# A change to a kernel

A Trainium2 kernel in raw Bass. Each change is traced through the code before it is run; then its result is given, and at the end why.

## The inputs

From the reference program:

~~~python
kernel_name = 'mk_conv_preact_d1_conv_nchw768_fd60a1'
_drawn_inputs = setup_inputs
def setup_inputs(seed: int = 0):
    np.random.seed(seed)
    _w = jnp.asarray
    def _rec_inputs():
        import jax
        import jax.numpy as jnp
        _gk = jax.random.key(seed)
        x = -0.0001538 + 1 * jax.random.normal(jax.random.fold_in(_gk, 1), (8, 768, 32, 32), jnp.float32)
        return x
    x = _rec_inputs()
    def _L0_conv_setup():
        import jax, jax.numpy as jnp
        import numpy as np
        N_HEADS = 12
        D_EMBED = 768
        D_HEAD = D_EMBED // N_HEADS
        key = jax.random.key(seed)
        k1, k2, k3, k4, k5 = jax.random.split(key, 5)
        b, c, h, w = (8, D_EMBED, 32, 32)
        scale = 1.0 / np.sqrt(D_EMBED)
        return {'x': jax.random.normal(k1, (b, c, h, w), dtype=jnp.float32), 'in_proj_w': jax.random.normal(k2, (3 * D_EMBED, D_EMBED), dtype=jnp.float32) * scale, 'in_proj_b': jax.random.normal(k3, (3 * D_EMBED,), dtype=jnp.float32) * 0.02, 'out_proj_w': jax.random.normal(k4, (D_EMBED, D_EMBED), dtype=jnp.float32) * scale, 'out_proj_b': jax.random.normal(k5, (D_EMBED,), dtype=jnp.float32) * 0.02}
    _L0_conv_all = _L0_conv_setup()
    _L0_conv_in = {k: v for k, v in _L0_conv_all.items() if k in ('in_proj_w', 'in_proj_b', 'out_proj_w', 'out_proj_b', )}
    del _L0_conv_all
    return {
        "x": x,
        "L0_conv_in_proj_w": _L0_conv_in["in_proj_w"],
        "L0_conv_in_proj_b": _L0_conv_in["in_proj_b"],
        "L0_conv_out_proj_w": _L0_conv_in["out_proj_w"],
        "L0_conv_out_proj_b": _L0_conv_in["out_proj_b"],
    }
def setup_inputs(seed=0):
    import zlib
    import numpy as np
    out = dict(_drawn_inputs(seed))
    spreads = {}
    factors = {'L0_conv_in_proj_b': 2.841, 'L0_conv_out_proj_b': 2.783}
    for name, (base, spread) in spreads.items():
        noise = np.random.default_rng([zlib.crc32(name.encode()), seed]).standard_normal(out[name].shape)
        drawn = base * np.exp(spread * noise) if base else spread * noise
        out[name] = jnp.asarray(drawn.astype(out[name].dtype))
    for name, factor in factors.items():
        out[name] = (out[name] * factor).astype(out[name].dtype)
    return out
~~~

## The kernel

This version passes the check below. Parts that the changes do not touch are left out, as marked.

~~~python
from contextlib import ExitStack
import concourse.bass as bass
from concourse import mybir
F32 = mybir.dt.float32
F32R = mybir.dt.float32r
ALU = mybir.AluOpType
ACT = mybir.ActivationFunctionType
AX_X = mybir.AxisListType.X
P = 128
HALF = 512
D = 64
GROUPS = 32
GN_EPS = 1e-5
SCALE = 0.125
def conv_attention_kernel(nc, x, w_all, b_qkv, b_out, group_mean, out):
    B, C, S = x.shape
    CT = C // P
    PAIRS = C // P
    KT = S // P
    NH = S // HALF
    STEPS = 2 * KT
    N = B * PAIRS
    HEADS = 2 * N
    TILES = N * STEPS
    UNIT = CT * P
    LAG = 2
    PARTS = PAIRS - 2
    PART = CT * NH // PARTS
    STAT_STEPS = (0, 1, 5)
    MAXES = {2: (0,), 3: (1, 2), 4: (3, 4), 5: (5, 6), 6: (7,)}
    OUTS = CT * NH
    PH = 3
    CONSTS = 16 * (1 + 3 * PAIRS)
    assert S == NH * HALF and NH == 2 and D * 2 == P and CT == 6 and PART == len(STAT_STEPS) and KT * P == S
    w_hi_dram = nc.dram_tensor("w_hi_scratch", [PAIRS * 3, P, UNIT], F32, kind="Internal").ap()
    w_lo_dram = nc.dram_tensor("w_lo_scratch", [PAIRS * 3, P, UNIT], F32, kind="Internal").ap()
    wo_hi_dram = nc.dram_tensor("wo_hi_scratch", [CT, P, PAIRS, P], F32, kind="Internal").ap()
    wo_lo_dram = nc.dram_tensor("wo_lo_scratch", [CT, P, PAIRS, P], F32, kind="Internal").ap()
    o_dram = nc.dram_tensor("o_scratch", [N, NH, 2, P, HALF], F32, kind="Internal").ap()
    inv_dram = nc.dram_tensor("inv_scratch", [2, S], F32, kind="Internal").ap()
    x_dram = x.rearrange("b (p j) s -> b p j s", j=CT)
    out_dram = out.rearrange("b (p j) s -> b p j s", j=CT)
    def half_of(i):
        return slice(i * HALF, (i + 1) * HALF)
# ... lines 45 to 57 left out
    bank_of = {c: (0, 1, 0, 1, 1)[k] for k, c in enumerate(chains[0:5])}
    ends = {c: -1 for c in chains[0:5]}
# ... lines 60 to 64 left out
    nth = {}
    for kind in ("qk", "v", "out"):
        nth.update({c: k + 1 for k, c in enumerate([c for c in chains if c[0] == kind])})
    def out_chain(b, c):
        return ("out", b, *divmod(c, CT))
# ... lines 70 to 80 left out
    def turn_step(n):
        return 14 if n % PAIRS == PAIRS - 1 else 6
# ... lines 83 to 87 left out
    UNIT_STEPS = {4: lambda n: ("qk", n + 1, 0), 7: lambda n: ("wo", n, 0), 11: lambda n: ("qk", n + 1, 1),
                  13: lambda n: ("v", n + 2, 0)}
    def unit_of(s):
        n, g = divmod(s, STEPS)
        return unit_no.get(UNIT_STEPS[g](n)) if g in UNIT_STEPS and n < PAIRS else None
    def added(s):
        return s // KT * (KT - 1) + s % KT if s >= 0 else 0
    with ExitStack() as ctx:
        def sb(name, shape, dt=F32):
            return ctx.enter_context(nc.sbuf_tensor(name, shape, dt))
        def ps(name, shape):
            return ctx.enter_context(nc.psum_tensor(name, shape, F32))
        def sem(name):
            return ctx.enter_context(nc.semaphore(name))
# ... lines 102 to 107 left out
        qa = sb("qa", [P, 2, S], F32R)
        ka = sb("ka", [P, 2, S], F32R)
        qb = sb("qb", [P, 2, S], F32R)
        kb = sb("kb", [P, 2, S], F32R)
        v = sb("v", [P, 2, KT, 2, P], F32R)
        work = sb("work", [P, CT, S])
        p_f = work[:, 0:2, :]
        v_t = work[:, 2, :]
        o_n = work[:, 3, :].rearrange("p (i s) -> p i s", i=NH)
        rcp = work[:, 4, :].rearrange("p (i s) -> p i s", i=NH)
        xr = work[:, 5, :].rearrange("p (i s) -> p i s", i=2)
        ph = sb("ph", [P, PH, S], F32R)
# ... lines 120 to 125 left out
        inv_row = sb("inv_row", [KT, P])
# ... lines 127 to 131 left out
        ball = sb("ball", [P, 3 * PAIRS])
# ... lines 133 to 143 left out
        ps_m = ps("ps_m", [P, S])
        ps_o = ps("ps_o", [P, S])
        ps_c = [ps(f"ps_c{i}", [P, HALF]) for i in range(2)]
# ... lines 147 to 152 left out
        w_stored = {name: sem(f"w_stored_{name}") for name in ("qk", "v", "wo")}
# ... lines 154 to 169 left out
        inv_out = sem("inv_out")
        rcp_in = sem("rcp_in")
# ... lines 172 to 178 left out
        x_hi = sem("x_hi")
        x_lo = sem("x_lo")
        chain_done = sem("chain_done")
        qk_read = sem("qk_read")
        v_read = sem("v_read")
        qk_hi = sem("qk_hi")
        qk_dup = sem("qk_dup")
        v_turned = sem("v_turned")
        v_hi = sem("v_hi")
        v_lo = sem("v_lo")
        max_ready = sem("max_ready")
        max_done = sem("max_done")
        scores = sem("scores")
        p_exp = sem("p_exp")
        p_hi = sem("p_hi")
        p_lo = sem("p_lo")
        p_sum = sem("p_sum")
        pv = sem("pv")
        den_turned = sem("den_turned")
        den_done = sem("den_done")
        inv_turned = sem("inv_turned")
        inv_copied = sem("inv_copied")
        den_inv = sem("den_inv")
        bot = sem("bot")
        o_added = sem("o_added")
        o_norm = sem("o_norm")
# ... lines 205 to 207 left out
        block = ctx.enter_context(nc.Block())
        def wait(eng, s, value):
            if value > 0:
                eng.wait_ge(s, value)
        def raw_unit(u):
            return xs[:, u % 2, 0:UNIT] if u < 4 else work[:, 5, 0:UNIT]
        def unit_tiles(u):
            return {"qk": wqk, "v": w2, "wo": w1}[units[u][0]]
        def unit_free(eng, u):
            name, n, h = units[u]
            before = [k for k in range(u) if units[k][0] == name]
            if before:
                eng.wait_ge(w_stored[name], 32 * len(before))
                if name == "qk":
                    eng.wait_ge(chain_done, number["qk", n - 1 + h, 1 - h, 1] + 1)
                elif name == "v":
                    eng.wait_ge(chain_done, number["v", n - 1, 0, 1] + 1)
        def in_unit(t, x):
            return t.rearrange("p (j t d) -> p j t d", t=2, d=D)[:, :, x, :]
        def flat(t):
            return t[:].rearrange("p j n -> p (j n)")
        def x_slot(b, j):
            return xs[:, j % 3, :] if b else work[:, j, :]
# ... lines 231 to 238 left out
        def turn_bank(n, i):
            return ps_o[:, half_of(i)] if n == 0 else ps_c[0][:]
        def w2_no(use):
            return w2_loads.index(use)
        @block.sync
        def _(sp):
            def load_slot(b, j):
                sp.dma_start(xs[:, j % 3, :], x_dram[b, :, j, :]).then_inc(xs_in[j % 3], 16)
            def load_raw(u):
                name, n, h = units[u]
                first = {"qk": h, "v": 2, "wo": 3}[name] * UNIT
                sp.dma_start(raw_unit(u), w_all[n][:, first:first + UNIT]).then_inc(w_raw_in[u % 2], 16)
            def store_unit(u):
                name, n, h = units[u]
                sp.wait_ge(w_lo_done, u + 1)
                for t, d, do in zip(unit_tiles(u), (w_hi_dram, w_lo_dram), (wo_hi_dram, wo_lo_dram)):
                    dst = do[:, :, n, :].rearrange("j p n -> p j n") if name == "wo" else d[
                        3 * n + (2 if name == "v" else h)].rearrange("p (j n) -> p j n", j=CT)
                    sp.dma_start(dst, t[:].bitcast(F32)).then_inc(w_stored[name], 16)
            def next_unit(u):
                store_unit(u)
                if u + 1 < len(units):
                    load_raw(u + 1)
            def load_unit(tiles, u, done):
                for t, d in zip(tiles, (w_hi_dram, w_lo_dram)):
                    sp.dma_start(t[:].bitcast(F32), d[u].rearrange("p (j n) -> p j n", j=CT)).then_inc(done, 16)
            def load_out_unit(tiles, j, done):
                for t, d in zip(tiles, (wo_hi_dram, wo_lo_dram)):
                    sp.dma_start(t[:].bitcast(F32), d[j]).then_inc(done, 16)
            def turn_max(hd):
                sp.wait_ge(max_copied, hd + 1)
                sp.dma_start(qb[D:D + 1, hd % 2, :].bitcast(F32).rearrange("o (t p) -> o t p", p=P), max_row[:].bitcast(F32)).then_inc(max_in, 16)
            def spread_rcp(hd):
                sp.wait_ge(inv_copied, hd + 1)
                sp.dma_start(inv_dram[hd % 2].rearrange("(t p) -> t p", p=P), inv_row[:]).then_inc(inv_out, 16)
                sp.wait_ge(inv_out, 16 * (hd + 1))
                row = inv_dram[hd % 2:hd % 2 + 1, :].broadcast_to([D, S])
                first = D * (hd % 2)
                sp.dma_start(rcp[first:first + D, :, :].rearrange("p i s -> p (i s)"), row).then_inc(rcp_in, 16)
            def load_residual(e, o):
                b, half, j = o[1:]
                wait(sp, stored[e], 16 * ((nth[o] - 1) // 2))
                sp.dma_start(xr[:, e, :], x_dram[b, :, j, half_of(half)]).then_inc(xr_in[e], 16)
            def spill(n, i):
                sp.wait_ge(o_hi, NH * n + i + 1)
                sp.wait_ge(o_lo, NH * n + i + 1)
                for k, t in enumerate((oh, ol)):
                    sp.dma_start(o_dram[n, i, k], t[:].bitcast(F32)).then_inc(o_spilled, 16)
            def load_o(b, half, pairs, tiles, done):
                for k, t in enumerate(tiles):
                    src = o_dram[b * PAIRS + pairs.start:b * PAIRS + pairs.stop, half, k]
                    sp.dma_start(t[:, pairs, :].bitcast(F32), src.rearrange("k p s -> p k s")).then_inc(done, 16)
            def store(e, o):
                b, half, j = o[1:]
                sp.wait_ge(y_done, nth[o])
                sp.dma_start(out_dram[b, :, j, half_of(half)], xr[:, e, :]).then_inc(stored[e], 16)
# ... lines 295 to 311 left out
            for n in range(N):
# ... lines 313 to 378 left out
                if PAIRS <= n + 1 < N:
                    sp.wait_ge(chain_done, number["qk", n + 1, 0, 1] + 1)
                    load_unit(wqk, 3 * ((n + 1) % PAIRS) + 1, wqk_in)
                if n + 1 < PAIRS:
# ... lines 383 to 407 left out
            for e in range(2):
                sp.wait_ge(stored[e], 16 * (B - 1) * OUTS // 2)
            sp.wait_ge(p_lo, TILES)
            sp.wait_ge(p_sum, added(TILES - 1))
            for j in range(CT):
                sp.dma_start(spare[CT + j], x_dram[B - 1, :, j, half_of(1)]).then_inc(tail_x_in[1], 16)
            for c in range(OUTS):
                half, j = divmod(c, CT)
                o = out_chain(B - 1, c)
                sp.wait_ge(y_done, nth[o])
                sp.dma_start(out_dram[B - 1, :, j, half_of(half)], spare[c]).then_inc(stored[c % 2], 16)
            for e in range(2):
                sp.wait_ge(stored[e], 16 * (B * OUTS // 2))
        @block.gpsimd
        def _(pool):
            def rstd(b):
                pool.wait_ge(gn_step, b * 4 + 4)
                nc.gpsimd.tensor_tensor(g_rstd[:], g_var[:], minus_half[:], ALU.pow).then_inc(gn_rstd, 1)
            nc.gpsimd.memset(ident[:], 0.0).then_inc(consts_set, 1)
            pool.wait_ge(consts_set, 1)
            nc.gpsimd.affine_select(out=ident[:], in_=ident[:], compare_op=ALU.not_equal, fill=1.0, base=0,
                                    pattern=[[-1, P]], channel_multiplier=1).then_inc(consts_set, 1)
            pool.wait_ge(consts_set, 2)
            nc.gpsimd.memset(minus_half[:], -0.5).then_inc(consts_set, 1)
            pool.wait_ge(consts_set, 3)
            nc.gpsimd.memset(kb[D:D + 1, :, :].bitcast(F32), 1.0).then_inc(consts_set, 1)
            pool.wait_ge(consts_set, 4)
            rstd(0)
            pool.wait_ge(gn_rstd, 1)
            pool.wait_ge(consts_in, CONSTS)
            q_bias = ball[0:D, :].rearrange("p (k u) -> p k u", u=3)[:, :, 0:2]
            nc.gpsimd.tensor_scalar(q_bias, q_bias, SCALE, None, ALU.mult).then_inc(consts_set, 1)
            def duplicate(c):
                name, n, h, i = c
                k = 2 * (nth[c] - 1)
                pool.wait_ge(qk_hi, k + 2)
                nc.gpsimd.tensor_copy(qa[D:P, h, half_of(i)], qa[0:D, h, half_of(i)]).then_inc(qk_dup, 1)
                pool.wait_ge(qk_dup, k + 1)
                nc.gpsimd.tensor_copy(kb[0:D, h, half_of(i)], ka[D:P, h, half_of(i)]).then_inc(qk_dup, 1)
                pool.wait_ge(qk_dup, k + 2)
            def normalise(hd):
                pool.wait_ge(rcp_in, 16 * hd)
                pool.wait_ge(o_added, hd)
                pool.wait_ge(p_lo, min(KT * hd + 4, TILES))
                first = D * ((hd - 1) % 2)
                rows = o_n[first:first + D, :, :].rearrange("p i s -> p (i s)")
                nc.gpsimd.tensor_tensor(rows, rows, rcp[first:first + D, :, :].rearrange("p i s -> p (i s)"), ALU.mult).then_inc(o_norm, 1)
            def o_low(n, i, high, low):
                pool.wait_ge(o_hi, NH * n + i + 1)
                nc.gpsimd.tensor_tensor(low, o_n[:, i, :], high.bitcast(F32), ALU.subtract).then_inc(o_lo, 1)
            for c in chains[0:2]:
                duplicate(c)
            for s in range(TILES):
                n, g = divmod(s, STEPS)
                b, pair = divmod(n, PAIRS)
                if g % 2 == 0:
                    c = slots[n][g // 2 - 1] if g else slots[n - 1][7] if n else chains[4]
                    if c and c[0] == "qk":
                        wait(pool, p_lo, s)
                        wait(pool, o_norm, s // KT - 1)
                        wait(pool, o_lo, NH * (n - 1) + (2 if g > 8 else 1 if g > 6 else 0))
                        duplicate(c)
                if n and g in (6, 8):
                    o_low(n - 1, g // 8, oh[:], ol[:])
                if s // KT and s % KT == 4:
                    normalise(s // KT)
                    pool.wait_ge(o_norm, s // KT)
                pool.wait_ge(p_hi, s + 1)
                pool.wait_ge(p_sum, added(s))
                wait(pool, pv, s - 1)
                nc.gpsimd.tensor_tensor(pl[:, s % 2, :], p_f[:, s % 2, :], ph[:, s % PH, :].bitcast(F32), ALU.subtract).then_inc(p_lo, 1)
                if b + 1 < B and pair == PARTS and g == 10:
                    rstd(b + 1)
                    pool.wait_ge(gn_rstd, b + 2)
            normalise(HEADS)
            for i in range(NH):
                if i == 0:
                    pool.wait_ge(o_norm, HEADS)
                o_low(N - 1, i, tail_last[0][:, i, :], tail_last[1][:, i, :])
        @block.scalar
        def _(act):
            def split_high(u):
                act.wait_ge(w_raw_in[u % 2], 16 * (u // 2 + 1))
                unit_free(act, u)
                high, raw = flat(unit_tiles(u)[0]), raw_unit(u)
                if units[u][0] == "qk":
                    nc.scalar.activation(in_unit(high, 0), in_unit(raw, 0), ACT.Copy, scale=SCALE)
                    nc.scalar.activation(in_unit(high, 1), in_unit(raw, 1), ACT.Copy).then_inc(w_hi_done, 1)
                else:
                    nc.scalar.activation(high, raw, ACT.Copy).then_inc(w_hi_done, 1)
            def centre(b, j):
                act.wait_ge(mean_read, b + 1)
                if b:
                    act.wait_ge(xs_in[j % 3], 16 * (2 * (b - 1) + j // 3 + 1))
                nc.scalar.activation(x_slot(b, j), x_slot(b, j), ACT.Identity, bias=g_nmean[:]).then_inc(x_cent, 1)
            def normalise_hi(b, j):
                act.wait_ge(gn_rstd, b + 1)
                if b:
                    act.wait_ge(x_cent, CT // 2 + (b - 1) * CT + j + 1)
                    act.wait_ge(chain_done, number["qk", b * PAIRS - 1, 1, 1] + 1)
                elif j % 2:
                    act.wait_ge(x_cent_odd, j // 2 + 1)
                else:
                    act.wait_ge(x_cent, j // 2 + 1)
                nc.scalar.activation(xh[:, j, :], x_slot(b, j), ACT.Copy, scale=g_rstd[:]).then_inc(x_hi, 1)
            def read_chain(c):
                name, n, h, i = c
                if name == "qk":
                    act.wait_ge(chain_done, number[c] + 1)
                    bank = ps_c[bank_of[c]]
                    col = 3 * (n % PAIRS) + h
                    for rows, dst in ((slice(0, D), qa), (slice(D, P), ka)):
                        nc.scalar.activation(dst[rows, h, half_of(i)], bank[rows, :], ACT.Identity,
                                             bias=ball[rows, col:col + 1]).then_inc(qk_hi, 1)
                elif name == "v":
                    act.wait_ge(chain_done, number[c] + 1)
                    if i == 0:
                        wait(act, v_turned, NH * n)
                    bank = ps_c[bank_of[c]]
                    col = 3 * (n % PAIRS) + 2
                    nc.scalar.activation(v_t[:, half_of(i)], bank[:], ACT.Identity, bias=ball[:, col:col + 1]).then_inc(v_read, 1)
            def v_high(n, i):
                act.wait_ge(v_turned, NH * n + i + 1)
                wait(act, pv, STEPS * (n - 1))
                nc.scalar.activation(v[:, n % 2, i * KT // 2:(i + 1) * KT // 2, :, 0:D],
                                     turn_bank(n, i).rearrange("p (t h d) -> p t h d", h=2, d=D), ACT.Copy).then_inc(v_hi, 1)
            def o_high(n, i, high):
                act.wait_ge(o_norm, 2 * n + 2)
                if n < N - 1:
                    wait(act, o_spilled, 32 * (NH * n + i))
                nc.scalar.activation(high, o_n[:, i, :], ACT.Copy).then_inc(o_hi, 1)
            split_high(0)
            split_high(1)
            for j in range(0, CT, 2):
                centre(0, j)
            for j in range(CT):
                normalise_hi(0, j)
            act.wait_ge(consts_in, CONSTS)
            act.wait_ge(consts_set, 5)
            for c in chains[0:2]:
                read_chain(c)
# ... lines 549 to 554 left out
            for s in range(TILES + 2):
# ... lines 556 to 565 left out
                        read_chain(c)
                if s < TILES:
                    act.wait_ge(scores, s + 1)
                    wait(act, p_lo, s - 1)
                    wait(act, p_sum, added(s - 1 if s % KT == 2 else s - 2))
                    nc.scalar.activation(p_f[:, s % 2, :], ps_s[:], ACT.Exp).then_inc(p_exp, 1)
                    act.wait_ge(p_exp, s + 1)
                    wait(act, pv, s - 2)
                    nc.scalar.activation(ph[:, s % PH, :], p_f[:, s % 2, :], ACT.Copy).then_inc(p_hi, 1)
                if hd and t == 1:
                    first = D * ((hd - 1) % 2)
                    act.wait_ge(pv, s - 1)
                    if first == 0:
                        wait(act, o_lo, NH * (hd // 2))
                    nc.scalar.activation(o_n[first:first + D, :, :].rearrange("p i s -> p (i s)"), ps_o[D - first:P - first, :],
                                         ACT.Copy).then_inc(bot, 1)
                if s < TILES and n and g in (5, 7):
                    o_high(n - 1, g // 7, oh[:])
                if s < TILES and b + 1 < B and pair == PAIRS - 1:
                    if 1 <= g < 1 + CT:
                        normalise_hi(b + 1, g - 1)
                    if g < CT:
                        centre(b + 1, g)
# ... lines 589 to 593 left out
        def _(dve):
            def statistics(b, c, src):
                return nc.vector.bn_stats(st[:, c, :], src)
            def average(b):
                dve.wait_ge(stats_done, CT + b * PARTS)
                nc.vector.bn_aggr(mv[:], st[:]).then_inc(gn_step, 1)
            def read_mean(b):
                dve.wait_ge(mean_ready, 2 * b + 1)
                nc.vector.tensor_scalar(g_nmean[:], ps_m[:, HALF:HALF + 1], -1.0, None, ALU.mult).then_inc(mean_read, 1)
                dve.wait_ge(mean_read, b + 1)
                nc.vector.tensor_tensor(g_diff[:], mv[:, 0:1], g_nmean[:], ALU.add).then_inc(gn_step, 1)
                dve.wait_ge(gn_step, 4 * b + 2)
                nc.vector.scalar_tensor_tensor(g_sq[:], g_diff[:], g_diff[:], mv[:, 1:2], ALU.mult, ALU.add).then_inc(gn_step, 1)
            def read_var(b):
                dve.wait_ge(mean_ready, 2 * b + 2)
                nc.vector.tensor_scalar(g_var[:], ps_m[:, HALF:HALF + 1], GN_EPS, None, ALU.add).then_inc(gn_step, 1)
            def normalise_lo(b, j):
                dve.wait_ge(x_hi, b * CT + j + 1)
                nc.vector.scalar_tensor_tensor(xl[:, j, :], x_slot(b, j), g_rstd[:], xh[:, j, :].bitcast(F32),
                                               ALU.mult, ALU.subtract).then_inc(x_lo, 1)
            def read_chain(c):
                name, n, h, i = c
                bank = ps_c[bank_of[c]]
                if name == "qk":
                    col = 3 * (n % PAIRS) + h
                    dve.wait_ge(qk_hi, 2 * nth[c] - 1)
                    nc.vector.scalar_tensor_tensor(qb[0:D, h, half_of(i)], bank[0:D, :], ball[0:D, col:col + 1],
                                                   qa[0:D, h, half_of(i)].bitcast(F32), ALU.add, ALU.subtract)
                    dve.wait_ge(qk_hi, 2 * nth[c])
                    nc.vector.scalar_tensor_tensor(ka[0:D, h, half_of(i)], bank[D:P, :], ball[D:P, col:col + 1],
                                                   ka[D:P, h, half_of(i)].bitcast(F32), ALU.add, ALU.subtract).then_inc(qk_read, 1)
                elif name == "out":
                    e, j = (nth[c] - 1) % 2, i
                    dve.wait_ge(xr_in[e], 16 * ((nth[c] - 1) // 2 + 1))
                    dve.wait_ge(chain_done, number[c] + 1)
                    nc.vector.scalar_tensor_tensor(xr[:, e, :], bank[:], bout[:, j:j + 1], xr[:, e, :],
                                                   ALU.add, ALU.add).then_inc(y_done, 1)
            def v_low(n, i):
                dve.wait_ge(v_hi, NH * n + i + 1)
                part = v[:, n % 2, i * KT // 2:(i + 1) * KT // 2, :, :]
                nc.vector.tensor_tensor(part[:, :, :, D:P], turn_bank(n, i).rearrange("p (t h d) -> p t h d", h=2, d=D),
                                        part[:, :, :, 0:D].bitcast(F32), ALU.subtract).then_inc(v_lo, 1)
            def split_low(u):
                dve.wait_ge(w_hi_done, u + 1)
                (high, low), raw = [flat(t) for t in unit_tiles(u)], raw_unit(u)
                high = high.bitcast(F32)
                if units[u][0] == "qk":
                    nc.vector.scalar_tensor_tensor(in_unit(low, 0), in_unit(raw, 0), SCALE, in_unit(high, 0), ALU.mult, ALU.subtract)
                    nc.vector.tensor_tensor(in_unit(low, 1), in_unit(raw, 1), in_unit(high, 1), ALU.subtract).then_inc(w_lo_done, 1)
                else:
                    nc.vector.tensor_tensor(low, raw, high, ALU.subtract).then_inc(w_lo_done, 1)
            def maximum(hd, m, bank):
                dve.wait_ge(max_ready, KT * hd + m + 1)
                nc.vector.tensor_reduce(nmx[:, hd % 2, m:m + 1], bank[:], AX_X, ALU.max, negate=True).then_inc(max_done, 1)
            def copy_maxima(hd):
                dve.wait_ge(max_turned, hd + 1)
                nc.vector.tensor_copy(max_row[:], ps_m[0:KT, 0:P]).then_inc(max_copied, 1)
            for j in range(CT):
                dve.wait_ge(x0_in[j], 16)
                for k in range(NH):
                    last = statistics(0, j * NH + k, x_slot(0, j)[:, half_of(k)])
# ... lines 655 to 658 left out
            for j in range(1, CT, 2):
                nc.vector.tensor_scalar(x_slot(0, j), x_slot(0, j), g_nmean[:], None, ALU.add).then_inc(x_cent_odd, 1)
            split_low(0)
            for j in range(CT):
                normalise_lo(0, j)
            split_low(1)
            dve.wait_ge(consts_in, CONSTS)
            dve.wait_ge(consts_set, 5)
            for c in chains[0:2]:
                read_chain(c)
            for m in range(2):
                maximum(0, m, (ps_m, ps_s)[m % 2])
            for i in range(NH):
                v_low(0, i)
            split_low(2)
            for m in range(2, KT):
                maximum(0, m, (ps_m, ps_s)[m % 2])
            copy_maxima(0)
            split_low(3)
            for s in range(TILES + 3):
# ... lines 679 to 681 left out
                last = n < N and b + 1 < B and pair == PAIRS - 1
                if hd and t == 1:
                    dve.wait_ge(den_turned, hd)
                    nc.vector.tensor_reduce(den[:], ps_m[:].rearrange("p (t k) -> p t k", k=P), AX_X, ALU.add).then_inc(den_done, 1)
                    dve.wait_ge(den_done, hd)
                    nc.vector.reciprocal(dinv[:], den[:]).then_inc(den_inv, 1)
                if hd and t == 2:
                    dve.wait_ge(inv_turned, hd)
                    nc.vector.tensor_copy(inv_row[:], ps_m[0:KT, 0:P]).then_inc(inv_copied, 1)
                if t == 7 and hd + 1 < HEADS:
                    copy_maxima(hd + 1)
                for i in range(NH):
                    m, at = divmod(s - 1 - i, STEPS)
                    if m >= 0 and m + 1 < N and at == turn_step(m):
                        v_low(m + 1, i)
                if last and 2 <= g < 2 + CT:
                    normalise_lo(b + 1, g - 2)
                if b + 1 < B and pair == PARTS and g == 8:
                    read_mean(b + 1)
                if b + 1 < B and pair == PARTS and g == 10:
                    read_var(b + 1)
                if g % 2 == 0 and s < TILES:
                    c = slots[n][g // 2 - 1] if g else slots[n - 1][7] if n else chains[4]
                    if c:
                        read_chain(c)
                maxes = MAXES.get(t, ()) if hd + 1 < HEADS else ()
                if maxes:
                    maximum(hd + 1, maxes[0], ps_m)
                if s < TILES and t:
                    dve.wait_ge(p_exp, s + 1)
                    if t == 1:
                        wait(dve, den_turned, hd)
                    else:
                        dve.wait_ge(p_sum, added(s) - 1)
                    nc.vector.tensor_tensor(sums[:], p_f[:, (s - 1) % 2, :] if t == 1 else sums[:], p_f[:, s % 2, :],
                                            ALU.add).then_inc(p_sum, 1)
                if len(maxes) > 1:
                    maximum(hd + 1, maxes[1], ps_m)
                first = D * ((hd - 1) % 2)
                o_rows = o_n[first:first + D, :, :].rearrange("p i s -> p (i s)")
                if hd and t == 1:
                    dve.wait_ge(bot, hd)
                    nc.vector.tensor_tensor(o_rows, ps_o[first:first + D, :], o_rows, ALU.add).then_inc(o_added, 1)
                if s < TILES and unit_of(s) is not None:
                    split_low(unit_of(s))
                if s < TILES and b + 1 < B and 1 <= pair <= PARTS and g in STAT_STEPS:
                    k = STAT_STEPS.index(g)
                    if k == 0:
                        dve.wait_ge(part_in, (b * PARTS + pair) * 16)
                    done = statistics(b + 1, (pair - 1) * PART + k, xs[:].rearrange("p r s -> p (r s)")[:, half_of(k)])
                    if k == PART - 1:
# ... lines 733 to 735 left out
            for c in range(OUTS):
                half, j = divmod(c, CT)
                o = out_chain(B - 1, c)
                dve.wait_ge(tail_x_in[half], 16 * CT)
                dve.wait_ge(chain_done, number[o] + 1)
                nc.vector.scalar_tensor_tensor(spare[c], tail_bank[j], bout[:, j:j + 1], spare[c],
                                               ALU.add, ALU.add).then_inc(y_done, 1)
        @block.tensor
        def _(pe):
            pe.wait_ge(gmean_in, 16)
            def mean(b, i):
                pe.wait_ge(gn_step, 4 * b + 1 + 2 * i)
                nc.tensor.matmul(ps_m[:, HALF:HALF + 1], gmean[:], mv[:, 0:1] if i == 0 else g_sq[:],
                                 start=True, stop=True).then_inc(mean_ready, 1)
            def chain_read(c):
                s, per = {"qk": (qk_read, 1), "v": (v_read, 1), "out": (y_done, 1)}[c[0]]
                pe.wait_ge(s, nth[c] * per)
            def bank_free(c):
                before = [a for a in chains[max(0, number[c] - 9):number[c]] if bank_of[a] == bank_of[c]]
                if before:
                    chain_read(before[-1])
            def run_chain(c, js):
                name, n, h, i = c
                bank = ps_c[bank_of[c]]
                if js.start == 0:
                    bank_free(c)
                if name in ("qk", "v"):
                    w = wqk if name == "qk" else w2
                    if i == 0 and js.start == 0:
                        if n < PAIRS:
                            pe.wait_ge(w_lo_done, unit_no[name, n, h] + 1)
                        elif name == "qk":
                            pe.wait_ge(wqk_in, 32 * (2 * (n - PAIRS) + h + 1))
# ... lines 769 to 776 left out
                else:
                    b, half, j_out = c[1:]
                    w = (w1, w2)[(nth[c] - 1) % 2]
                    if js.start == 0:
                        if (nth[c] - 1) % 2 == 0:
                            pe.wait_ge(w1_in, 32 * ((nth[c] - 1) // 2 + 1))
                        else:
                            pe.wait_ge(w2_in, 32 * (w2_no(c) + 1))
# ... lines 785 to 793 left out
                                                    stop=(j == CT - 1 and k == 2))
                if js.stop == CT:
                    last.then_inc(chain_done, 1)
            def max_tile(hd, m, bank):
                n, h = divmod(hd, 2)
                if m == 0:
                    pe.wait_ge(qk_read, nth["qk", n, h, 1])
                    pe.wait_ge(qk_dup, 2 * nth["qk", n, h, 1])
                for i in range(NH):
                    last = nc.tensor.matmul(bank[:, half_of(i)], qa[:, h, m * P:(m + 1) * P], ka[:, h, half_of(i)], start=True, stop=True)
                last.then_inc(max_ready, 1)
            def next_max(hd, m):
                if m == 0:
                    wait(pe, inv_copied, hd - 1)
                pe.wait_ge(max_done, KT * hd + m)
                max_tile(hd, m, ps_m)
            def turn_max(hd):
                pe.wait_ge(max_done, KT * (hd + 1))
                nc.tensor.transpose(ps_m[0:KT, 0:P], nmx[:, hd % 2, :], ident[:]).then_inc(max_turned, 1)
            def turn_v(n, i):
                pe.wait_ge(v_read, nth["v", n, 0, NH - 1])
                bank = turn_bank(n, i)
                for k in range(KT // 2):
                    at = i * HALF + k * P
                    last = nc.tensor.transpose(bank[:, k * P:(k + 1) * P], v_t[:, at:at + P], ident[:])
                last.then_inc(v_turned, 1)
            def values(u):
                n, h, t = u // STEPS, u // KT % 2, u % KT
                pe.wait_ge(p_hi, u + 1)
                if t == 0:
                    wait(pe, o_added, u // KT)
                    if h == 0:
                        pe.wait_ge(v_lo, NH * (n + 1))
                for i in range(NH):
                    nc.tensor.matmul(ps_o[:, half_of(i)], v[:, n % 2, t, h, :], ph[:, u % PH, half_of(i)], start=(t == 0), stop=False)
                pe.wait_ge(p_lo, u + 1)
                for i in range(NH):
                    last = nc.tensor.matmul(ps_o[:, half_of(i)], v[:, n % 2, t, h, :], pl[:, u % 2, half_of(i)], start=False,
                                            stop=(t == KT - 1))
                last.then_inc(pv, 1)
            def tail_part(c, ks):
                half, j = divmod(c, CT)
                w, (o_h, o_l) = tail_w[j], tail_o[half]
                for k in ks:
                    h, l = (o_h[:, k, :], o_l[:, k, :]) if k < PAIRS - 1 else [t[:, half, :] for t in tail_last]
                    for m, (ww, oo) in enumerate(((w[0], h), (w[0], l), (w[1], h))):
                        last = nc.tensor.matmul(tail_bank[j], ww[:, k, :], oo, start=(k == 0 and m == 0),
                                                stop=(k == PAIRS - 1 and m == 2))
                if ks.stop == PAIRS:
                    last.then_inc(chain_done, 1)
# ... lines 844 to 848 left out
            for m in range(KT):
                wait(pe, max_done, m - 1)
                max_tile(0, m, (ps_m, ps_s)[m % 2])
                if m == 1:
# ... lines 853 to 857 left out
            for s in range(TILES + 2):
# ... lines 859 to 862 left out
                c = slots[n][g // 2] if s < TILES else None
                js = range(0, CT // 2) if g % 2 == 0 else range(CT // 2, CT)
                maxes = MAXES.get(t, ()) if hd + 1 < HEADS else ()
                if s < TILES:
                    wait(pe, p_exp, s)
                    if t == 0:
                        pe.wait_ge(max_in, 16 * (hd + 1))
                    rows = slice(t * P, (t + 1) * P)
                    for i in range(NH):
                        nc.tensor.matmul(ps_s[:, half_of(i)], ka[:, h, rows], qa[:, h, half_of(i)], start=True, stop=False)
                    for i in range(NH):
                        last = nc.tensor.matmul(ps_s[:, half_of(i)], kb[0:D + 1, h, rows], qb[0:D + 1, h, half_of(i)],
                                                start=False, stop=True)
                    last.then_inc(scores, 1)
                if c and js.start == 0 and bank_of[c] == 0:
                    turned = len([m for m in range(N - 1) for i in range(NH) if STEPS * m + turn_step(m) + i < s]) + NH
                    pe.wait_ge(v_lo, turned)
                if t == 2:
                    if b + 1 < B and pair == PARTS and g == 10:
                        pe.wait_ge(gn_step, 4 * b + 8)
                    if c:
                        run_chain(c, js)
                    if maxes:
# ... lines 886 to 898 left out
                if hd and t == 0:
                    pe.wait_ge(p_sum, (KT - 1) * hd)
                    wait(pe, max_copied, min(hd + 1, HEADS))
                    if s < TILES and b + 1 < B and pair == PARTS and g == 8:
                        pe.wait_ge(mean_read, b + 2)
# ... lines 904 to 906 left out
                if hd and t == 1:
                    pe.wait_ge(den_inv, hd)
                    nc.tensor.transpose(ps_m[0:KT, 0:P], dinv[:], ident[:]).then_inc(inv_turned, 1)
                if t == 6 and hd + 1 < HEADS:
                    turn_max(hd + 1)
                if s < TILES and n + 1 < N and g - turn_step(n) in range(NH):
                    if g > turn_step(n):
                        pe.wait_ge(v_lo, NH * (n + 1) + 1)
                    turn_v(n + 1, g - turn_step(n))
                if s < TILES and b + 1 < B and pair == PARTS and g in (7, 9):
                    pe.wait_ge(*((max_done, KT * (2 * n + 2)) if g == 7 else (den_inv, 2 * n + 1)))
                    mean(b + 1, g // 9)
            chain_read(out_chain(B - 2, OUTS - 1))
            pe.wait_ge(inv_copied, HEADS)
            pe.wait_ge(max_done, KT * HEADS)
            pe.wait_ge(p_exp, TILES)
            pe.wait_ge(tail_w_in, 16 * 12)
            pe.wait_ge(o_in, 96 * (B - 1) + 32)
# ... lines 925 to 931 left out
            for c in range(CT, OUTS):
                pe.wait_ge(y_done, nth[out_chain(B - 1, c - CT)])
                tail_part(c, range(0, PAIRS))
def kernel(x, L0_conv_in_proj_w, L0_conv_in_proj_b, L0_conv_out_proj_w, L0_conv_out_proj_b):
# ... lines 936 to 939 left out
    B, C, H, W = x.shape
    S, CT, PAIRS = H * W, C // P, C // P
# ... lines 942 to 958 left out
    args = [nc.dram_tensor(n, a.shape, mybir.dt.from_np(a.dtype), kind="ExternalInput").ap() for n, a in arrays.items()]
    out = nc.dram_tensor("out_dram", (B, C, S), F32, kind="ExternalOutput").ap()
# ... lines 961 to 964 left out
~~~

## The check

Each version is built for the chip and then run in the instruction-level simulator with its race detector on. The run must end, and the outputs must be finite and agree with the reference within bounds. A version can fail by a data race, a semaphore race, a deadlock, NaN or inf, wrong values, a read of memory that it has not written, or a refusal by the build. The simulator fills memory that was never written with NaN and refuses most reads of bytes that still belong to an earlier tile.

## Change 1, to the kernel above

~~~diff
--- before.py
+++ after.py
@@ -182,7 +182,9 @@
         qk_read = sem("qk_read")
         v_read = sem("v_read")
         qk_hi = sem("qk_hi")
-        qk_dup = sem("qk_dup")
+        k_low = sem("k_low")
+        q_dup = sem("q_dup")
+        k_dup = sem("k_dup")
         v_turned = sem("v_turned")
         v_hi = sem("v_hi")
         v_lo = sem("v_lo")
@@ -439,19 +441,15 @@
             nc.gpsimd.tensor_scalar(q_bias, q_bias, SCALE, None, ALU.mult).then_inc(consts_set, 1)
             def duplicate(c):
                 name, n, h, i = c
-                k = 2 * (nth[c] - 1)
-                pool.wait_ge(qk_hi, k + 2)
-                nc.gpsimd.tensor_copy(qa[D:P, h, half_of(i)], qa[0:D, h, half_of(i)]).then_inc(qk_dup, 1)
-                pool.wait_ge(qk_dup, k + 1)
-                nc.gpsimd.tensor_copy(kb[0:D, h, half_of(i)], ka[D:P, h, half_of(i)]).then_inc(qk_dup, 1)
-                pool.wait_ge(qk_dup, k + 2)
-            def normalise(hd):
-                pool.wait_ge(rcp_in, 16 * hd)
-                pool.wait_ge(o_added, hd)
-                pool.wait_ge(p_lo, min(KT * hd + 4, TILES))
-                first = D * ((hd - 1) % 2)
-                rows = o_n[first:first + D, :, :].rearrange("p i s -> p (i s)")
-                nc.gpsimd.tensor_tensor(rows, rows, rcp[first:first + D, :, :].rearrange("p i s -> p (i s)"), ALU.mult).then_inc(o_norm, 1)
+                pool.wait_ge(qk_hi, 2 * nth[c])
+                nc.gpsimd.tensor_copy(qa[D:P, h, half_of(i)], qa[0:D, h, half_of(i)]).then_inc(q_dup, 1)
+                pool.wait_ge(q_dup, nth[c])
+                nc.gpsimd.tensor_copy(kb[0:D, h, half_of(i)], ka[D:P, h, half_of(i)]).then_inc(k_dup, 1)
+                pool.wait_ge(k_dup, nth[c])
+            def normalise(n, i):
+                pool.wait_ge(rcp_in, 32 * (n + 1))
+                pool.wait_ge(o_added, 2 * (n + 1))
+                nc.gpsimd.tensor_tensor(o_n[:, i, :], o_n[:, i, :], rcp[:, i, :], ALU.mult).then_inc(o_norm, 1)
             def o_low(n, i, high, low):
                 pool.wait_ge(o_hi, NH * n + i + 1)
                 nc.gpsimd.tensor_tensor(low, o_n[:, i, :], high.bitcast(F32), ALU.subtract).then_inc(o_lo, 1)
@@ -464,14 +462,13 @@
                     c = slots[n][g // 2 - 1] if g else slots[n - 1][7] if n else chains[4]
                     if c and c[0] == "qk":
                         wait(pool, p_lo, s)
-                        wait(pool, o_norm, s // KT - 1)
+                        wait(pool, o_norm, NH * (n if g >= 8 else n - 1))
                         wait(pool, o_lo, NH * (n - 1) + (2 if g > 8 else 1 if g > 6 else 0))
                         duplicate(c)
                 if n and g in (6, 8):
                     o_low(n - 1, g // 8, oh[:], ol[:])
-                if s // KT and s % KT == 4:
-                    normalise(s // KT)
-                    pool.wait_ge(o_norm, s // KT)
+                if n and g in (4, 5):
+                    normalise(n - 1, g - 4)
                 pool.wait_ge(p_hi, s + 1)
                 pool.wait_ge(p_sum, added(s))
                 wait(pool, pv, s - 1)
@@ -479,10 +476,9 @@
                 if b + 1 < B and pair == PARTS and g == 10:
                     rstd(b + 1)
                     pool.wait_ge(gn_rstd, b + 2)
-            normalise(HEADS)
             for i in range(NH):
-                if i == 0:
-                    pool.wait_ge(o_norm, HEADS)
+                normalise(N - 1, i)
+            for i in range(NH):
                 o_low(N - 1, i, tail_last[0][:, i, :], tail_last[1][:, i, :])
         @block.scalar
         def _(act):
@@ -516,7 +512,7 @@
                     act.wait_ge(chain_done, number[c] + 1)
                     bank = ps_c[bank_of[c]]
                     col = 3 * (n % PAIRS) + h
-                    for rows, dst in ((slice(0, D), qa), (slice(D, P), ka)):
+                    for rows, dst in ((slice(D, P), ka), (slice(0, D), qa)):
                         nc.scalar.activation(dst[rows, h, half_of(i)], bank[rows, :], ACT.Identity,
                                              bias=ball[rows, col:col + 1]).then_inc(qk_hi, 1)
                 elif name == "v":
@@ -532,7 +528,7 @@
                 nc.scalar.activation(v[:, n % 2, i * KT // 2:(i + 1) * KT // 2, :, 0:D],
                                      turn_bank(n, i).rearrange("p (t h d) -> p t h d", h=2, d=D), ACT.Copy).then_inc(v_hi, 1)
             def o_high(n, i, high):
-                act.wait_ge(o_norm, 2 * n + 2)
+                act.wait_ge(o_norm, NH * n + i + 1)
                 if n < N - 1:
                     wait(act, o_spilled, 32 * (NH * n + i))
                 nc.scalar.activation(high, o_n[:, i, :], ACT.Copy).then_inc(o_hi, 1)
@@ -569,9 +565,6 @@
                     wait(act, p_lo, s - 1)
                     wait(act, p_sum, added(s - 1 if s % KT == 2 else s - 2))
                     nc.scalar.activation(p_f[:, s % 2, :], ps_s[:], ACT.Exp).then_inc(p_exp, 1)
-                    act.wait_ge(p_exp, s + 1)
-                    wait(act, pv, s - 2)
-                    nc.scalar.activation(ph[:, s % PH, :], p_f[:, s % 2, :], ACT.Copy).then_inc(p_hi, 1)
                 if hd and t == 1:
                     first = D * ((hd - 1) % 2)
                     act.wait_ge(pv, s - 1)
@@ -579,6 +572,10 @@
                         wait(act, o_lo, NH * (hd // 2))
                     nc.scalar.activation(o_n[first:first + D, :, :].rearrange("p i s -> p (i s)"), ps_o[D - first:P - first, :],
                                          ACT.Copy).then_inc(bot, 1)
+                if s < TILES:
+                    act.wait_ge(p_exp, s + 1)
+                    wait(act, pv, s - 2)
+                    nc.scalar.activation(ph[:, s % PH, :], p_f[:, s % 2, :], ACT.Copy).then_inc(p_hi, 1)
                 if s < TILES and n and g in (5, 7):
                     o_high(n - 1, g // 7, oh[:])
                 if s < TILES and b + 1 < B and pair == PAIRS - 1:
@@ -611,17 +608,20 @@
                 dve.wait_ge(x_hi, b * CT + j + 1)
                 nc.vector.scalar_tensor_tensor(xl[:, j, :], x_slot(b, j), g_rstd[:], xh[:, j, :].bitcast(F32),
                                                ALU.mult, ALU.subtract).then_inc(x_lo, 1)
+            def read_q(c):
+                name, n, h, i = c
+                col = 3 * (n % PAIRS) + h
+                dve.wait_ge(qk_hi, 2 * nth[c])
+                nc.vector.scalar_tensor_tensor(qb[0:D, h, half_of(i)], ps_c[bank_of[c]][0:D, :], ball[0:D, col:col + 1],
+                                               qa[0:D, h, half_of(i)].bitcast(F32), ALU.add, ALU.subtract).then_inc(qk_read, 1)
             def read_chain(c):
                 name, n, h, i = c
                 bank = ps_c[bank_of[c]]
                 if name == "qk":
                     col = 3 * (n % PAIRS) + h
                     dve.wait_ge(qk_hi, 2 * nth[c] - 1)
-                    nc.vector.scalar_tensor_tensor(qb[0:D, h, half_of(i)], bank[0:D, :], ball[0:D, col:col + 1],
-                                                   qa[0:D, h, half_of(i)].bitcast(F32), ALU.add, ALU.subtract)
-                    dve.wait_ge(qk_hi, 2 * nth[c])
                     nc.vector.scalar_tensor_tensor(ka[0:D, h, half_of(i)], bank[D:P, :], ball[D:P, col:col + 1],
-                                                   ka[D:P, h, half_of(i)].bitcast(F32), ALU.add, ALU.subtract).then_inc(qk_read, 1)
+                                                   ka[D:P, h, half_of(i)].bitcast(F32), ALU.add, ALU.subtract).then_inc(k_low, 1)
                 elif name == "out":
                     e, j = (nth[c] - 1) % 2, i
                     dve.wait_ge(xr_in[e], 16 * ((nth[c] - 1) // 2 + 1))
@@ -666,6 +666,7 @@
             dve.wait_ge(consts_set, 5)
             for c in chains[0:2]:
                 read_chain(c)
+                read_q(c)
             for m in range(2):
                 maximum(0, m, (ps_m, ps_s)[m % 2])
             for i in range(NH):
@@ -685,9 +686,6 @@
                     nc.vector.tensor_reduce(den[:], ps_m[:].rearrange("p (t k) -> p t k", k=P), AX_X, ALU.add).then_inc(den_done, 1)
                     dve.wait_ge(den_done, hd)
                     nc.vector.reciprocal(dinv[:], den[:]).then_inc(den_inv, 1)
-                if hd and t == 2:
-                    dve.wait_ge(inv_turned, hd)
-                    nc.vector.tensor_copy(inv_row[:], ps_m[0:KT, 0:P]).then_inc(inv_copied, 1)
                 if t == 7 and hd + 1 < HEADS:
                     copy_maxima(hd + 1)
                 for i in range(NH):
@@ -700,13 +698,19 @@
                     read_mean(b + 1)
                 if b + 1 < B and pair == PARTS and g == 10:
                     read_var(b + 1)
+                c = None
                 if g % 2 == 0 and s < TILES:
                     c = slots[n][g // 2 - 1] if g else slots[n - 1][7] if n else chains[4]
                     if c:
                         read_chain(c)
+                if hd and t == 2:
+                    dve.wait_ge(inv_turned, hd)
+                    wait(dve, inv_out, 16 * (hd - 1))
+                    nc.vector.tensor_copy(inv_row[:], ps_m[0:KT, 0:P]).then_inc(inv_copied, 1)
                 maxes = MAXES.get(t, ()) if hd + 1 < HEADS else ()
-                if maxes:
-                    maximum(hd + 1, maxes[0], ps_m)
+                if t != 2:
+                    for m in maxes:
+                        maximum(hd + 1, m, ps_m)
                 if s < TILES and t:
                     dve.wait_ge(p_exp, s + 1)
                     if t == 1:
@@ -715,8 +719,11 @@
                         dve.wait_ge(p_sum, added(s) - 1)
                     nc.vector.tensor_tensor(sums[:], p_f[:, (s - 1) % 2, :] if t == 1 else sums[:], p_f[:, s % 2, :],
                                             ALU.add).then_inc(p_sum, 1)
-                if len(maxes) > 1:
-                    maximum(hd + 1, maxes[1], ps_m)
+                if t == 2:
+                    for m in maxes:
+                        maximum(hd + 1, m, ps_m)
+                if c and c[0] == "qk":
+                    read_q(c)
                 first = D * ((hd - 1) % 2)
                 o_rows = o_n[first:first + D, :, :].rearrange("p i s -> p (i s)")
                 if hd and t == 1:
@@ -759,6 +766,9 @@
                 bank = ps_c[bank_of[c]]
                 if js.start == 0:
                     bank_free(c)
+                    if bank_of[c] == 0 and ends[c] >= 0:
+                        turned = len([m for m in range(N - 1) for k in range(NH) if STEPS * m + turn_step(m) + k < ends[c] - 1]) + NH
+                        pe.wait_ge(v_lo, turned)
                 if name in ("qk", "v"):
                     w = wqk if name == "qk" else w2
                     if i == 0 and js.start == 0:
@@ -797,8 +807,8 @@
             def max_tile(hd, m, bank):
                 n, h = divmod(hd, 2)
                 if m == 0:
-                    pe.wait_ge(qk_read, nth["qk", n, h, 1])
-                    pe.wait_ge(qk_dup, 2 * nth["qk", n, h, 1])
+                    pe.wait_ge(k_low, nth["qk", n, h, 1])
+                    pe.wait_ge(q_dup, nth["qk", n, h, 1])
                 for i in range(NH):
                     last = nc.tensor.matmul(bank[:, half_of(i)], qa[:, h, m * P:(m + 1) * P], ka[:, h, half_of(i)], start=True, stop=True)
                 last.then_inc(max_ready, 1)
@@ -866,6 +876,8 @@
                 if s < TILES:
                     wait(pe, p_exp, s)
                     if t == 0:
+                        pe.wait_ge(qk_read, nth["qk", n, h, 1])
+                        pe.wait_ge(k_dup, nth["qk", n, h, 1])
                         pe.wait_ge(max_in, 16 * (hd + 1))
                     rows = slice(t * P, (t + 1) * P)
                     for i in range(NH):
@@ -874,9 +886,6 @@
                         last = nc.tensor.matmul(ps_s[:, half_of(i)], kb[0:D + 1, h, rows], qb[0:D + 1, h, half_of(i)],
                                                 start=False, stop=True)
                     last.then_inc(scores, 1)
-                if c and js.start == 0 and bank_of[c] == 0:
-                    turned = len([m for m in range(N - 1) for i in range(NH) if STEPS * m + turn_step(m) + i < s]) + NH
-                    pe.wait_ge(v_lo, turned)
                 if t == 2:
                     if b + 1 < B and pair == PARTS and g == 10:
                         pe.wait_ge(gn_step, 4 * b + 8)
~~~

### Trace

1. The diff in order.
- Semaphores: `qk_dup` goes; `k_low`, `q_dup`, `k_dup` come.
- Pool `duplicate`: one count per chain on each of `q_dup`, `k_dup`.
- Pool `normalise(n, i)`: all 128 partitions of half `i`, at g 4 and 5, instead of one head's 64 rows at t 4; the drain waits around it go.
- Pool: `duplicate`'s `o_norm` threshold; the tail.
- ACT: `ka` before `qa` in `read_chain`; `o_high` threshold; the `ph` copy moves behind `bot`.
- DVE: `read_q` split out; the `inv_row` copy moves later and gains `inv_out`; maxima are reordered around the sum.
- PE: the bank-0 `v_lo` wait moves into `run_chain` using `ends`; `max_tile` waits on `k_low`, `q_dup`; scores at t 0 wait on `qk_read`, `k_dup`.

2. Operands of the maxima. The matmul reads all of `qa` and `ka`. `ka[D:P]` is ACT's first write, `ka[0:D]` is DVE's after `qk_hi >= 2*nth-1`, counted by `k_low`. `qa[0:D]` is ACT's second, `qa[D:P]` is Pool's after `qk_hi >= 2*nth`, counted by `q_dup`. For head 0, nth is 2: `k_low` 2 and `q_dup` 2 cover both halves. All four regions have a producer behind the two waits.

3. Operands of the scores. They add `kb[0:D]` (Pool, `k_dup`) and `qb[0:D]` (`read_q`, `qk_read`). Both waits are at t 0 with the nth of i=1. Row D of `kb` is the memset, row D of `qb` comes with `max_in`. Covered.

4. PSUM collision in the chain bank? With `qk_hi` at 2*nth-1, ACT may be reading `bank[0:D]` for `qa`. DVE then reads `bank[D:P]`. These are quadrants 0-1 against 2-3; the Trainium skill's PSUM page says different quadrants of one bank may be accessed together. `read_q` reads `bank[0:D]` only after 2*nth, when ACT is finished. DVE has one PSUM input in each. The swap in ACT matches the swap in DVE.

5. Could the late `read_q` deadlock at t 2? DVE order is `read_chain`, `inv_row` copy, sum, `maximum(hd+1, 0)`, `read_q`. PE at t 2 does `run_chain` and then the max. If the new chain used the bank of the chain being read at that step, `bank_free` would wait on `qk_read`, and DVE would wait on `max_ready`: a cycle. The assignment lines for later chains are left out. The prologue gives `chains[4]` bank 1, read at s=0. Turning uses `ps_c[0]` at g 6-7 or 14-15, so slots 3 and 7 need bank 1; this fits strict alternation (even slots 0, odd slots 1). Then slot 1 at g 2 waits for the read at g 0 and slot 5 at g 10 for the read at g 8, both earlier on DVE. No printed line makes the cycle.

6. Prologue banks: `chains[2]`, bank 0, needs `qk_read` 1, and `chains[3]`, bank 1, needs 2. The prologue loop has `read_q(c)` after each `read_chain(c)`, before any maximum. Reached.

7. `normalise` counts. `normalise(n-1, 0)` and `(n-1, 1)` give `o_norm` 2n-1 and 2n. `o_high(n-1, 0)` at g 5 wants 2(n-1)+1 = 2n-1, and i=1 at g 7 wants 2n. `duplicate` wants 2(n-1) before g 8 and 2n from g 8. At n=1, g=10: 2, issued at g 5. Tail: `normalise(N-1, i)` reaches 2N, as ACT needs. Each is issued before its waiter's own predecessor work can block it.

8. Are both heads ready? For n-1, `o_added` must be 2n; DVE reaches that at s=16n+1 (g 1). `rcp_in` must be 32n, after `spread_rcp(2n-1)`, fed by the copy at g 2. Pool waits at g 4. Two rcp DMAs may now share the count, but the threshold is the full sum of all issued, so no partial count can meet it provided the next one is not yet issued. That is step 9.

9. Next overwrite of `rcp[0:D]`: `spread_rcp(2n)` needs `inv_copied` 2n+1, DVE at g 10 of n. DVE at g 9 waits `bot`; ACT's `bot` with hd=2n+1 has first=0 and waits `o_lo` 2n. That is `o_low(n-1, 1)`, behind `o_hi` 2n, behind `o_norm` 2n. So both normalisations are complete before the DMA is issued. Rows 64-127 come at g 2 of n+1, later still.

10. `o_n` under the wider normalise. `bot` at g 9 writes rows 0-63 after `o_lo` 2n; `bot` at g 1 of n+1 writes rows 64-127, after ACT already passed that wait. The unnormalised head sits in rows 0-63 until g 4. No in-place pass catches half a pair. Pool's own read-after-write into `o_low` goes through `o_hi`, hence `o_norm`.

11. Scratch reuse. `inv_row`: the copy for hd overwrites what `spread_rcp(hd-2)`... corrected: zero-based hd-2 is the immediately preceding one, and its `inv_out` total is 16*(hd-1), exactly the new wait. `inv_dram[1]` is rewritten by spread 2n+1; its previous reader, spread 2n-1, is covered by `rcp_in` 32n at g 4 of n. `inv_dram[0]` likewise by g 10. Closed.

12. ACT's `bot` before `ph` at t 1. `bot` wants `pv` s-1, so tiles to s-2. `values(s-2)` needs `p_hi` s-1 and `p_lo` s-1, both from step s-2. At s=9: `values(7)` needs 8 and 8, while the delayed copy gives `p_hi` 10. The DVE sum needs `p_exp` and, at t 1, `den_turned`, not the delayed copy. No circle.

13. Maxima before the sum at t 3-5. The second max at s needs `max_done` of the first and possibly `values(s-2)`, whose Pool input needs `p_sum` of `added(s-2)`: already there. Part of the PE placement is left out. At t 2 the sum comes first and needs `exp(s)`, which needs `scores(s)`, issued before `run_chain`, and `p_sum` of s-1. `inv_copied` precedes the max and PE waits for it before overwriting `ps_m`.

14. `v_lo` wait. For a bank-0 chain starting at s=8 the old count is the turns below 8: 6 and 7, both. If `ends` is the last step 9, the new test is also below 8; one more would change nothing at this even start. `ends` beyond the prologue is set in left-out lines. Prologue chains carry -1 and skip; they precede every later turn, and n=0 turns in `ps_o`.

15. Overwriting old q and k. `duplicate` at g 8 waits `p_lo` s, which implies `exp(s-1)` and so the scores of head 0. `read_q` follows `qk_hi`, which ACT issues behind that same exp. At g 0 the same holds for head 1. Pool drops drains only around a 128-partition instruction with no operand shared with `pl`; after each `duplicate` the waits remain.

16. Weighing. The riskiest new access is the `rcp` read spanning two heads; the `bot` wait on `o_lo` closes its overwrite, and `rcp_in >= 32 * (n + 1)` its arrival. Residual risk is bank alternation, the meaning of `ends`, and left-out SP lines. The forecast is that the version passes; a deadlock at t 2 would be the next candidate.

Verdict before the run: it passes the check (chance of passing: 77 in 100).

### Result

The version passed the check. It also gave the right result on a Trainium2 chip.

## Why change 1 passed

A near version failed with a data race:

~~~text
RaceCondition: Single-core race (core 0)
WRITE(inv_row) without proper synchronization with prior op READ(inv_row) that updates inv_out to 1520, but this WRITE only waited on inv_out >= 1504. The prior op is SDMA packets on HWDGE queue of SP (qSPDynamicHW) engines 0,1,2,3,4,5,6,7 (#1292 on engine 0).
Prior Instruction I-2291 :  SP DMACopy wait:S[inv_copied]>=95 out=[dt.float32@inv_scratch_set:[[128, 8], [1, 128]]] in=[dt.float32@inv_row_set:[[128, 8], [1, 128]]] queue=qSPDynamicHW mode=Copy oob_is_err=True cce_op=AluOpType.bypass single_packet=False ant_dge_precooked=True  update:S[inv_out]+=16
[cut]
~~~

From that version to this one:

~~~diff
--- before.py
+++ after.py
@@ -706,4 +706,5 @@
                 if hd and t == 2:
                     dve.wait_ge(inv_turned, hd)
+                    wait(dve, inv_out, 16 * (hd - 1))
                     nc.vector.tensor_copy(inv_row[:], ps_m[0:KT, 0:P]).then_inc(inv_copied, 1)
                 maxes = MAXES.get(t, ()) if hd + 1 < HEADS else ()
~~~

The easiest place to break was the single `inv_row` buffer. `spread_rcp` reads it by DMA, and DVE refills it for the next head. The added line is `wait(dve, inv_out, 16 * (hd - 1))`.

N is 48, so HEADS is 96. The near version's message names the DMA that waits `inv_copied` >= 95 and brings `inv_out` to 16 * 95 = 1520. The later write had only `inv_out` >= 1504 = 16 * 94 behind it. That write is the copy for hd = 96, and there the new line asks for exactly 1520.

Before the change, Pool's `normalise(95)` at t 4 waited `rcp_in` 1520. SP issues that rcp DMA only after `inv_out` 1520. `p_lo`, `pv` and `bot` carried the order to DVE. Now Pool normalises a whole pair at a time, one instruction per half, and waits for `rcp_in` in steps of 32: at n = 47 it asks for 32 * 47 = 1504, and next for 1536 after the loop, which itself needs copy 96.

Earlier heads were likely covered by SP's program order: the next `turn_max` feeds `max_in`, which the scores at t 0 need. After the last head no such transfer exists. The SP loop is left out, so this part is likely, not shown.

The trace in hindsight. The forecast was right. Step 11 decided it: it paired the `inv_row` refill with the preceding DMA read and found the total 16*(hd-1) equal to the new wait. It did not say that the old per-head `rcp_in` wait had carried this order, nor that the last head is the exposed one. 

Step 5 rested on an unprinted bank assignment, step 14 on the unprinted meaning of `ends`, and step 13 on unprinted PE placement. The pass settles these for the checker, as no cycle or race was found. Step 15 gives a thin reason for the dropped Pool waits. The stronger one is that the 128-partition `normalise` and the `pl` subtraction both start at partition 0, so each core keeps its own partitions.

To carry over. When a consumer's per-head wait becomes a per-pair wait, list every single buffer whose refill was ordered only through it, and test the last head, where the next head's transfers no longer supply an order.
